# Row attention with residual, then convolution and four-direction selective scan

A Trainium2 kernel in Tile, and a series of changes to it. Each change is traced through the code, then its result is given.

The kernel first normalises `x`, runs masked row attention in blocks of eight rows and writes `x2_d`; a second stage then projects, convolves and writes `xc_d` and `z_d`. The scan takes 128 chunks of 512 tokens in each of four passes, `ORDER = (2, 1, 3, 0)`, with eight groups `g` of four scans `i` per chunk. `prepare`, `store` and `finish` are generators, and `piece` advances them by one `yield` between the scan instructions. TensorE transposes, projects and sums into PSUM pool `sps`, whose tags "mm", `ur`, `dA` and `yp` take 2, 1, 4 and 1 banks; ScalarE evacuates and exponentiates, VectorE scans, GpSimd multiplies. Tile supplies the semaphores and the slots, and `manual_schedule` surrounds the scan.

## The inputs

The reference program's inputs, by name, type and shape:

~~~text
x: float32 [1, 256, 256, 128]
L0_conv_mask: float32 [1, 256, 256]
L0_conv_gamma: float32 [128]
L0_conv_beta: float32 [128]
L0_conv_Wq: float32 [128, 256]
L0_conv_Wk: float32 [128, 256]
L0_conv_Wv: float32 [128, 256]
L0_conv_Wb: float32 [128, 4]
L0_conv_Wu: float32 [128, 256]
L0_conv_bu: float32 [256]
L0_conv_Wo: float32 [256, 128]
L0_conv_bo: float32 [128]
L1_conv_w_in: float32 [512, 128]
L1_conv_conv_w: float32 [256, 1, 3, 3]
L1_conv_conv_b: float32 [256]
L1_conv_x_proj_w: float32 [4, 40, 256]
L1_conv_dt_w: float32 [4, 256, 8]
L1_conv_dt_b: float32 [4, 256]
L1_conv_A_logs: float32 [1024, 16]
L1_conv_Ds: float32 [1024]
L1_conv_ln_w: float32 [256]
L1_conv_ln_b: float32 [256]
L1_conv_w_out: float32 [128, 256]
~~~

## The kernel

This version passes the check below.

~~~python
from contextlib import ExitStack
import concourse.bass as bass
import concourse.tile as tile
from concourse import mybir
from concourse.masks import make_identity
from concourse._compat import with_exitstack
F32 = mybir.dt.float32
BF16 = mybir.dt.bfloat16
AF = mybir.ActivationFunctionType
ALU = mybir.AluOpType
AX = mybir.AxisListType
PSUM = bass.MemoryType.PSUM
DRAM = bass.MemoryType.DRAM
P = 128
S = 256
NT = S * S
D = 128
G = 32
H = 4
C = 64
DI = 256
NS = 16
R = 8
K = 4
T = 512
NCHUNK = NT // T
RB = 8
RS = 16
def rsqrt(nc, out, v, eps, neg_half):
    nc.gpsimd.tensor_scalar(out, v, eps, None, ALU.add)
    nc.gpsimd.tensor_tensor(out, out, neg_half.to_broadcast(list(out.shape)), ALU.pow)
def group_norm_finish(nc, pool, psum, stats, nblk, ones, neg_half):
    agg = pool.tile([P, G, 2], F32, name="gn_agg")
    for g in range(G):
        nc.vector.bn_aggr(agg[:, g, :], stats[:, g, :, :].rearrange("p b s -> p (b s)"))
    mean = pool.tile([P, G], F32, name="gn_mean")
    ps = psum.tile([P, G], F32, name="gn_ps", tag="gn_ps")
    nc.tensor.matmul(ps, ones, agg[:, :, 0], start=True, stop=True)
    nc.vector.tensor_copy(mean, ps)
    var = pool.tile([P, G], F32, name="gn_var")
    nc.vector.tensor_sub(var, agg[:, :, 0], mean)
    nc.vector.tensor_mul(var, var, var)
    nc.vector.tensor_add(var, var, agg[:, :, 1])
    ps2 = psum.tile([P, G], F32, name="gn_ps2", tag="gn_ps")
    nc.tensor.matmul(ps2, ones, var, start=True, stop=True)
    rstd = pool.tile([P, G], F32, name="gn_rstd")
    nc.vector.tensor_copy(rstd, ps2)
    rsqrt(nc, rstd, rstd, 1e-5, neg_half)
    m_row = pool.tile([P, G, D // G], F32, name="gn_m_row")
    r_row = pool.tile([P, G, D // G], F32, name="gn_r_row")
    nc.vector.tensor_copy(m_row, mean.unsqueeze(2).to_broadcast([P, G, D // G]))
    nc.vector.tensor_copy(r_row, rstd.unsqueeze(2).to_broadcast([P, G, D // G]))
    return m_row.rearrange("p g c -> p (g c)"), r_row.rearrange("p g c -> p (g c)")
@with_exitstack
def attention_and_scan_kernel(
    ctx: ExitStack,
    tc: tile.TileContext,
    x,
    mask,
    gamma,
    beta,
    Wq,
    Wk,
    Wv,
    Wb,
    Wu,
    bu,
    Wo,
    bo,
    w_inT,
    conv_w,
    conv_b,
    x_projT,
    dt_wT,
    dt_b,
    A_logs,
    Ds,
    ln_w,
    ln_b,
    w_outT,
    out,
):
    nc = tc.nc
    dram = ctx.enter_context(tc.tile_pool(name="dram", bufs=1, space=DRAM))
    xT_d = dram.tile([D, NT], F32, name="xT_d")
    pb_d = dram.tile([H, NT], F32, name="pb_d")
    x2_d = dram.tile([NT, D], F32, name="x2_d")
    xc_d = dram.tile([NT, DI], F32, name="xc_d")
    z_d = dram.tile([DI, NT], F32, name="z_d")
    y_d = {k: dram.tile([NT, DI], F32, name=f"y{k}_d") for k in (1, 2, 3)}
    const = ctx.enter_context(tc.tile_pool(name="const", bufs=1))
    ident = const.tile([P, P], F32, name="ident")
    make_identity(nc, ident)
    ones = const.tile([P, P], F32, name="ones")
    nc.vector.memset(ones, 1.0 / P)
    neg_half = const.tile([P, 1], F32, name="neg_half")
    nc.vector.memset(neg_half, -0.5)
    front = ExitStack()
    stats2 = front.enter_context(tc.tile_pool(name="gn2", bufs=1)).tile(
        [P, G, S // RB, 6], F32, name="stats2"
    )
    layer0 = ExitStack()
    J = 64
    NBA = NT // (P * J)
    gn1 = layer0.enter_context(tc.tile_pool(name="gn1", bufs=1))
    with tc.tile_pool(name="gx", bufs=3) as gx, tc.tile_pool(
        name="gps", bufs=1, space=PSUM
    ) as gps:
        stats1 = gx.tile([P, G, NBA, 6], F32, name="stats1", bufs=1)
        for b in range(NBA):
            xt = gx.tile([P, J, D], F32, name="xt")
            nc.sync.dma_start(
                xt, x[b * P * J : (b + 1) * P * J, :].rearrange("(p j) c -> p j c", p=P)
            )
            for g in range(G):
                nc.vector.bn_stats(stats1[:, g, b, :], xt[:, :, 4 * g : 4 * g + 4])
        m1, r1 = group_norm_finish(nc, gn1, gps, stats1, NBA, ones, neg_half)
    wl0 = layer0.enter_context(tc.tile_pool(name="wl0", bufs=1))
    wq_s = wl0.tile([D, H * C], F32, name="wq_s")
    wk_s = wl0.tile([D, H * C], F32, name="wk_s")
    wv_s = wl0.tile([D, H * C], F32, name="wv_s")
    wu_s = wl0.tile([D, H * C], F32, name="wu_s")
    wb_s = wl0.tile([D, H], F32, name="wb_s")
    wo_s = wl0.tile([P, 2, D], F32, name="wo_s")
    bo_s = wl0.tile([P, D], F32, name="bo_s")
    bu_s = wl0.tile([P, 2], F32, name="bu_s")
    gamma_s = wl0.tile([D, 1], F32, name="gamma_s")
    beta_s = wl0.tile([D, 1], F32, name="beta_s")
    for t, src in (
        (wb_s, Wb),
        (gamma_s, gamma),
        (beta_s, beta),
        (wq_s, Wq),
        (wk_s, Wk),
        (wv_s, Wv),
        (wu_s, Wu),
        (wo_s, Wo.rearrange("(h p) m -> p h m", p=P)),
        (bo_s, bo.partition_broadcast(P)),
        (bu_s, bu),
    ):
        nc.scalar.dma_start(t, src)
    NSL = 2 * RB
    BT = RB * S
    with tc.tile_pool(name="ln", bufs=3) as ln, tc.tile_pool(
        name="lnps", bufs=3, space=PSUM
    ) as lnps:
        for b in range(S // RB):
            xb = ln.tile([P, NSL, D], F32, name="xb")
            nc.sync.dma_start(
                xb, x[b * BT : (b + 1) * BT, :].rearrange("(s p) c -> p s c", p=P)
            )
            xg = ln.tile([P, NSL, D], F32, name="xg")
            nc.gpsimd.tensor_tensor(
                xg, xb, m1.unsqueeze(1).to_broadcast([P, NSL, D]), ALU.subtract
            )
            nc.vector.tensor_tensor(
                xg, xg, r1.unsqueeze(1).to_broadcast([P, NSL, D]), ALU.mult
            )
            st = ln.tile([P, NSL, 6], F32, name="st")
            mv = ln.tile([P, NSL, 2], F32, name="mv")
            for s in range(NSL):
                nc.vector.bn_stats(st[:, s, :], xg[:, s, :])
            for s in range(NSL):
                nc.vector.bn_aggr(mv[:, s, :], st[:, s, :])
            rs = ln.tile([P, NSL], F32, name="rs")
            rsqrt(nc, rs, mv[:, :, 1], 1e-5, neg_half)
            for s in range(NSL):
                nc.vector.tensor_scalar(
                    xg[:, s, :],
                    xg[:, s, :],
                    mv[:, s, 0:1],
                    rs[:, s : s + 1],
                    ALU.subtract,
                    ALU.mult,
                )
            xT = ln.tile([D, BT], F32, name="xT")
            pb = ln.tile([H, BT], F32, name="pb")
            for q in range(NSL // 4):
                tp = lnps.tile([D, 512], F32, name="tp")
                for j in range(4):
                    nc.tensor.transpose(
                        tp[:, j * P : (j + 1) * P], xg[:, 4 * q + j, :], ident
                    )
                cols = slice(q * 512, (q + 1) * 512)
                nc.scalar.activation(
                    xT[:, cols], tp, AF.Identity, bias=beta_s, scale=gamma_s
                )
                pp = lnps.tile([H, 512], F32, name="pp")
                nc.tensor.matmul(pp, wb_s, xT[:, cols], start=True, stop=True)
                nc.scalar.copy(pb[:, cols], pp)
            nc.sync.dma_start(xT_d[:, b * BT : (b + 1) * BT], xT)
            nc.sync.dma_start(pb_d[:, b * BT : (b + 1) * BT], pb)
    with tc.tile_pool(name="abias", bufs=1) as ab:
        bias = ab.tile([P, 2, H, S], F32, name="bias")
        for h in range(H):
            nc.sync.dma_start(
                bias[:, :, h, :],
                pb_d[h, :].rearrange("(t q v) -> q t v", t=2, q=P),
            )
        mnat = ab.tile([P, 2, S], F32, name="mnat")
        nc.sync.dma_start(mnat, mask.rearrange("(t q) v -> q t v", q=P))
        maskT = ab.tile([P, 2, S], F32, name="maskT")
        with tc.tile_pool(name="mps", bufs=1, space=PSUM) as mps:
            mt = mps.tile([P, 2, S], F32, name="mt")
            for t in range(2):
                for st_ in range(2):
                    nc.tensor.transpose(
                        mt[:, t, st_ * P : (st_ + 1) * P],
                        mnat[:, st_, t * P : (t + 1) * P],
                        ident,
                    )
            nc.vector.tensor_copy(maskT, mt)
        mb = ab.tile([P, 2, S], F32, name="mb")
        nc.vector.tensor_scalar(mb, mnat, 1.0, 1e9, ALU.subtract, ALU.mult)
        for h in range(H):
            nc.vector.tensor_add(bias[:, :, h, :], bias[:, :, h, :], mb)
        with tc.tile_pool(name="ablk", bufs=2) as blk, tc.tile_pool(
            name="arow", bufs=2
        ) as row, tc.tile_pool(name="aps", bufs=2, space=PSUM) as aps:
            for b in range(S // RB):
                xT = blk.tile([D, BT], F32, name="xTa")
                nc.sync.dma_start(xT, xT_d[:, b * BT : (b + 1) * BT])
                xres = blk.tile([P, NSL, D], F32, name="xres")
                nc.sync.dma_start(
                    xres, x[b * BT : (b + 1) * BT, :].rearrange("(s p) c -> p s c", p=P)
                )
                x2 = blk.tile([P, NSL, D], F32, name="x2")
                fu = blk.tile([P, 2, BT], F32, name="fu")
                for q in range(BT // 512):
                    cols = slice(q * 512, (q + 1) * 512)
                    for w in range(2):
                        pj = aps.tile([P, 512], F32, name="pj", tag="pj")
                        nc.tensor.matmul(
                            pj, wu_s[:, w * P : (w + 1) * P], xT[:, cols], start=True, stop=True
                        )
                        nc.scalar.activation(
                            fu[:, w, cols], pj, AF.Sigmoid, bias=bu_s[:, w : w + 1]
                        )
                for q in range(BT // 512):
                    cols = slice(q * 512, (q + 1) * 512)
                    qT = row.tile([P, 2, 512], F32, name="qT")
                    kT = row.tile([P, 2, 512], F32, name="kT")
                    vt = row.tile([P, 4, H * C], F32, name="vt")
                    for w in range(2):
                        pj = aps.tile([P, 512], F32, name="pjq", tag="pj")
                        nc.tensor.matmul(
                            pj, wq_s[:, w * P : (w + 1) * P], xT[:, cols], start=True, stop=True
                        )
                        nc.scalar.mul(qT[:, w, :], pj, C ** (-0.5))
                        pj = aps.tile([P, 512], F32, name="pjk", tag="pj")
                        nc.tensor.matmul(
                            pj, wk_s[:, w * P : (w + 1) * P], xT[:, cols], start=True, stop=True
                        )
                        nc.scalar.copy(kT[:, w, :], pj)
                    for w in range(2):
                        pj = aps.tile([P, 2, H * C], F32, name="pjv", tag="pj")
                        for j in range(2):
                            s0 = q * 512 + (2 * w + j) * P
                            nc.tensor.matmul(
                                pj[:, j, :], xT[:, s0 : s0 + P], wv_s, start=True, stop=True
                            )
                        nc.vector.tensor_copy(vt[:, 2 * w : 2 * w + 2, :], pj)
                    for rr in range(2):
                        r = 2 * q + rr
                        c0 = rr * S
                        mx = row.tile([P, H, 2], F32, name="mx")
                        sm = row.tile([P, H, 2], F32, name="sm")
                        at = row.tile([P, H, 2, S], F32, name="at")
                        for h in range(H):
                            hp = (h % 2) * C
                            sc = aps.tile([P, 2, S], F32, name="sc")
                            for t in range(2):
                                nc.tensor.matmul(
                                    sc[:, t, :],
                                    kT[hp : hp + C, h // 2, c0 + t * P : c0 + (t + 1) * P],
                                    qT[hp : hp + C, h // 2, c0 : c0 + S],
                                    start=True,
                                    stop=True,
                                )
                            nc.vector.tensor_add(at[:, h], sc, bias[:, :, h, :])
                            nc.vector.tensor_reduce(
                                mx[:, h, :], at[:, h], AX.X, ALU.max, negate=True
                            )
                            for t in range(2):
                                nc.scalar.activation(
                                    at[:, h, t, :],
                                    at[:, h, t, :],
                                    AF.Exp,
                                    bias=mx[:, h, t : t + 1],
                                    accum_out=sm[:, h, t : t + 1],
                                )
                        nc.vector.reciprocal(sm, sm)
                        nc.gpsimd.tensor_tensor(
                            at,
                            at,
                            sm.unsqueeze(3).to_broadcast([P, H, 2, S]),
                            ALU.mult,
                        )
                        av = aps.tile([P, 2, S], F32, name="av", tag="av")
                        for h in range(H):
                            hp = (h % 2) * C
                            tp = aps.tile([P, 2, S], F32, name="atp")
                            for t in range(2):
                                for v in range(2):
                                    nc.tensor.transpose(
                                        tp[:, v, t * P : (t + 1) * P],
                                        at[:, h, t, v * P : (v + 1) * P],
                                        ident,
                                    )
                            aT = row.tile([P, 2, S], F32, name="aT", bufs=3)
                            if h % 2 == 0:
                                nc.scalar.copy(aT, tp)
                            else:
                                nc.vector.tensor_copy(aT, tp)
                            for v in range(2):
                                nc.tensor.matmul(
                                    av[hp : hp + C, h // 2, :],
                                    vt[:, 2 * rr + v, h * C : (h + 1) * C],
                                    aT[:, v, :],
                                    start=(v == 0),
                                    stop=(v == 1),
                                )
                        gt = row.tile([P, 2, S], F32, name="gt")
                        nc.vector.tensor_mul(gt, av, fu[:, :, r * S : (r + 1) * S])
                        wo = aps.tile([P, 2, D], F32, name="wo", tag="av")
                        for t in range(2):
                            for w in range(2):
                                nc.tensor.matmul(
                                    wo[:, t, :],
                                    gt[:, w, t * P : (t + 1) * P],
                                    wo_s[:, w, :],
                                    start=(w == 0),
                                    stop=(w == 1),
                                )
                        ob = row.tile([P, 2, D], F32, name="ob")
                        nc.vector.tensor_add(
                            ob, wo, bo_s.unsqueeze(1).to_broadcast([P, 2, D])
                        )
                        for t in range(2):
                            nc.vector.scalar_tensor_tensor(
                                x2[:, 2 * r + t, :],
                                ob[:, t, :],
                                maskT[:, t, b * RB + r : b * RB + r + 1],
                                xres[:, 2 * r + t, :],
                                ALU.mult,
                                ALU.add,
                            )
                for g in range(G):
                    nc.vector.bn_stats(stats2[:, g, b, :], x2[:, :, 4 * g : 4 * g + 4])
                nc.sync.dma_start(
                    x2_d[b * BT : (b + 1) * BT, :].rearrange("(s p) c -> p s c", p=P), x2
                )
    layer0.close()
    with tc.tile_pool(name="cw", bufs=1) as cw, tc.tile_pool(name="cs", bufs=2) as cs:
        win_s = cw.tile([D, 2 * DI], F32, name="win_s")
        nc.scalar.dma_start(win_s, w_inT)
        cw_s = cw.tile([P, 2, 9], F32, name="cw_s")
        nc.scalar.dma_start(cw_s, conv_w)
        cb_s = cw.tile([P, 2], F32, name="cb_s")
        nc.scalar.dma_start(cb_s, conv_b)
        diag = cw.tile([P, 2, 9, P], F32, name="diag")
        for h in range(2):
            for t in range(9):
                nc.vector.tensor_scalar(
                    diag[:, h, t, :], ident, cw_s[:, h, t : t + 1], None, ALU.mult
                )
        m_col = cw.tile([P, 1], F32, name="m_col")
        r_col = cw.tile([P, 1], F32, name="r_col")
        with tc.tile_pool(name="g2", bufs=1) as g2, tc.tile_pool(
            name="g2ps", bufs=1, space=PSUM
        ) as g2ps:
            m2, r2 = group_norm_finish(nc, g2, g2ps, stats2, S // RB, ones, neg_half)
            for col, src in ((m_col, m2), (r_col, r2)):
                tp = g2ps.tile([P, P], F32, name="g2t", tag="g2t")
                nc.tensor.transpose(tp, src, ident)
                nc.vector.tensor_copy(col, tp[:, 0:1])
        cps = tc.tile_pool(name="cps", bufs=2, space=PSUM)
        cp = cps.__enter__()
        W = S + 2
        prev = None
        for i in range(S // RS):
            xi = cs.tile([P, 2, RS + 2, W], F32, name="xi")
            nc.gpsimd.memset(xi[:, :, :, 0:1], 0.0)
            nc.gpsimd.memset(xi[:, :, :, W - 1 : W], 0.0)
            first, last = RS * i + 1, min(RS * i + RS + 1, S)
            if i == 0:
                first = 0
                nc.gpsimd.memset(xi[:, :, 0, :], 0.0)
            else:
                nc.gpsimd.tensor_copy(xi[:, :, 0:2, :], prev[:, :, RS : RS + 2, :])
            if last == S:
                nc.gpsimd.memset(xi[:, :, RS + 1, :], 0.0)
            prev = xi
            r = first
            while r < last:
                nr = min(2, last - r)
                n = nr * S
                toks = slice(r * S, r * S + n)
                xb = cs.tile([P, 4, D], F32, name="xbd", bufs=4)
                nc.sync.dma_start(
                    xb[:, : 2 * nr, :], x2_d[toks, :].rearrange("(s p) c -> p s c", p=P)
                )
                tp = cp.tile([P, 512], F32, name="tpd", tag="tr")
                for j in range(2 * nr):
                    nc.tensor.transpose(tp[:, j * P : (j + 1) * P], xb[:, j, :], ident)
                xn = cs.tile([P, 512], F32, name="xn")
                nc.vector.tensor_scalar(
                    xn[:, :n], tp[:, :n], m_col, r_col, ALU.subtract, ALU.mult
                )
                e = r - (RS * i - 1)
                for h in range(2):
                    pj = cp.tile([P, 512], F32, name="pxi", tag="pj")
                    nc.tensor.matmul(
                        pj[:, :n], win_s[:, h * P : (h + 1) * P], xn[:, :n], start=True, stop=True
                    )
                    nc.vector.tensor_copy(
                        xi[:, h, e : e + nr, 1 : S + 1],
                        pj[:, :n].rearrange("p (r w) -> p r w", w=S),
                    )
                zt = cs.tile([P, 2, 512], F32, name="zt")
                for h in range(2):
                    pj = cp.tile([P, 512], F32, name="pz", tag="pj")
                    nc.tensor.matmul(
                        pj[:, :n],
                        win_s[:, DI + h * P : DI + (h + 1) * P],
                        xn[:, :n],
                        start=True,
                        stop=True,
                    )
                    nc.scalar.activation(zt[:, h, :n], pj[:, :n], AF.Silu)
                nc.sync.dma_start(
                    z_d[:, toks].rearrange("(h p) t -> p h t", p=P), zt[:, :, :n]
                )
                r += nr
            for q in range(RS // 2):
                xct = cs.tile([P, 4, DI], F32, name="xct")
                for h in range(2):
                    pc = cp.tile([P, 2, S], F32, name="pc", tag="pc")
                    for t in range(9):
                        dy, dx = divmod(t, 3)
                        nc.tensor.matmul(
                            pc,
                            diag[:, h, t, :],
                            xi[:, h, 2 * q + dy : 2 * q + dy + 2, dx : dx + S],
                            start=(t == 0),
                            stop=(t == 8),
                        )
                    xcs = cs.tile([P, 512], F32, name="xcs")
                    nc.scalar.activation(
                        xcs,
                        pc.rearrange("p r w -> p (r w)"),
                        AF.Silu,
                        bias=cb_s[:, h : h + 1],
                    )
                    pt = cp.tile([P, 4, P], F32, name="pt", tag="pt")
                    for j in range(4):
                        nc.tensor.transpose(pt[:, j, :], xcs[:, j * P : (j + 1) * P], ident)
                    nc.vector.tensor_copy(xct[:, :, h * P : (h + 1) * P], pt)
                t0 = (RS * i + 2 * q) * S
                nc.sync.dma_start(
                    xc_d[t0 : t0 + 512, :].rearrange("(j p) d -> p j d", p=P), xct
                )
        cps.__exit__(None, None, None)
    front.close()
    NG = DI // 32
    NI = 4
    sw = ctx.enter_context(tc.tile_pool(name="sw", bufs=1))
    xw_in = sw.tile([P, K, 2, R + 2 * NS], F32, name="xw_in")
    nc.scalar.dma_start(xw_in, x_projT)
    dtw_s = sw.tile([R, K, DI], F32, name="dtw_s")
    nc.scalar.dma_start(dtw_s, dt_wT)
    dtb_s = sw.tile([P, K, 2], F32, name="dtb_s")
    nc.scalar.dma_start(dtb_s, dt_b)
    A_s = sw.tile([P, K, 2, 4, NI], F32, name="A_s")
    for j in range(4):
        for q in range(4):
            nc.sync.dma_start(
                A_s[32 * j : 32 * j + 32, :, :, q, :],
                A_logs[32 * q : 32 * q + 32, :, :, NI * j : NI * j + NI],
            )
    nc.scalar.activation(A_s, A_s, AF.Exp)
    nc.vector.tensor_scalar(A_s, A_s, -1.0, None, ALU.mult)
    D_s = sw.tile([P, K, 2], F32, name="D_s")
    nc.scalar.dma_start(D_s, Ds)
    lnw_s = sw.tile([P, 2], F32, name="lnw_s")
    nc.scalar.dma_start(lnw_s, ln_w)
    lnb_s = sw.tile([P, 2], F32, name="lnb_s")
    nc.scalar.dma_start(lnb_s, ln_b)
    wout_s = sw.tile([P, 2, D], F32, name="wout_s")
    nc.scalar.dma_start(wout_s, w_outT)
    gather = sw.tile([P, 32], F32, name="gather")
    nc.vector.tensor_add(gather, ident[:, 0:32], ident[:, 32:64])
    nc.vector.tensor_add(gather, gather, ident[:, 64:96])
    nc.vector.tensor_add(gather, gather, ident[:, 96:128])
    spread = sw.tile([P, 4, 4, 32], F32, name="spread")
    for q in range(4):
        nc.vector.tensor_copy(
            spread[:, q],
            ident[:, 32 * q : 32 * q + 32].unsqueeze(1).to_broadcast([P, 4, 32]),
        )
    neg_one = sw.tile([P, 1], F32, name="neg_one")
    nc.vector.memset(neg_one, -1.0)
    hst = sw.tile([P, NG, NI], F32, name="hst")
    kw = ctx.enter_context(tc.tile_pool(name="kw", bufs=2))
    io = ctx.enter_context(tc.tile_pool(name="io", bufs=2))
    wk = ctx.enter_context(tc.tile_pool(name="wk", bufs=2))
    sd = ctx.enter_context(tc.tile_pool(name="sd", bufs=2, space=DRAM))
    sps = ctx.enter_context(tc.tile_pool(name="sps", bufs=2, space=PSUM))
    ORDER = (2, 1, 3, 0)
    steps = [(k, c * T) for k in ORDER for c in range(NCHUNK)]
    def tokens(ap, k, a):
        if k >= 2:
            a = NT - T - a
        if k % 2 == 0:
            return [ap[a : a + T, :].rearrange("(j p) d -> p j d", p=P)]
        w0 = a // S
        v = ap.rearrange("(i p w) d -> p w i d", p=P, w=S)
        return [v[:, w, :, :] for w in range(w0, w0 + T // S)]
    def weights(k):
        wd = kw.tile([P, 2, DI], F32, name="wd")
        for h in range(2):
            tp = sps.tile([R, P], F32, name="tpw", tag="mm")
            nc.tensor.transpose(tp, xw_in[:, k, h, :R], ident)
            xd = kw.tile([R, P], F32, name="xd")
            nc.scalar.copy(xd, tp)
            pw = sps.tile([P, DI], F32, name="pw", tag="mm")
            nc.tensor.matmul(pw, xd, dtw_s[:, k, :], start=True, stop=True)
            nc.scalar.copy(wd[:, h, :], pw)
        dg = kw.tile([P, 2, P], F32, name="dg")
        for h in range(2):
            nc.scalar.mul(dg[:, h, :], ident, D_s[:, k, h : h + 1])
        return wd, dg
    loaded, prepared, scanned, summed, mats = {}, {}, {}, {}, {}
    def load(q):
        k, a = steps[q]
        xt = io.tile([P, 4, DI], F32, name="xtok")
        src = tokens(xc_d, k, a)
        n = 4 // len(src)
        for w, s in enumerate(src):
            nc.sync.dma_start(xt[:, n * w : n * w + n, :], s)
        loaded[q] = xt
    def prepare(q):
        k, a = steps[q]
        wd, dg = mats[k]
        xt = loaded.pop(q)
        xs = io.tile([P, 2, T], F32, name="xs")
        for h in range(2):
            tp = sps.tile([P, T], F32, name="tps", tag="mm")
            for j in range(4):
                nc.tensor.transpose(
                    tp[:, j * P : (j + 1) * P], xt[:, j, h * P : (h + 1) * P], ident
                )
            yield
            nc.scalar.copy(xs[:, h, ::-1] if k >= 2 else xs[:, h, :], tp)
            yield
        pb = sps.tile([2 * NS, T], F32, name="pb", tag="mm")
        for h in range(2):
            nc.tensor.matmul(
                pb, xw_in[:, k, h, R:], xs[:, h, :], start=(h == 0), stop=(h == 1)
            )
        yield
        bc = io.tile([2 * NS, T], F32, name="bc", bufs=1)
        nc.scalar.copy(bc, pb)
        bc_d = sd.tile([2 * NS, T], F32, name="bc_d")
        nc.sync.dma_start(bc_d, bc)
        yield
        e = io.tile([P, 2, T], F32, name="e", bufs=1)
        delta = io.tile([P, 2, T], F32, name="delta", bufs=1)
        for h in range(2):
            pv = sps.tile([P, T], F32, name="pv", tag="mm")
            for g in range(2):
                nc.tensor.matmul(
                    pv,
                    wd[:, g, h * P : (h + 1) * P],
                    xs[:, g, :],
                    start=(g == 0),
                    stop=(g == 1),
                )
            yield
            nc.scalar.activation(e[:, h, :], pv, AF.Abs, bias=dtb_s[:, k, h : h + 1])
            yield
            nc.scalar.activation(delta[:, h, :], pv, AF.Relu, bias=dtb_s[:, k, h : h + 1])
        yield
        nc.scalar.activation(e, e, AF.Exp, scale=-1.0)
        B_r = io.tile([P, NI, T], F32, name="B_r")
        C_r = io.tile([P, NI, T], F32, name="C_r")
        for m, t in enumerate((B_r, C_r)):
            for j in range(4):
                n = m * NS + NI * j
                nc.sync.dma_start(
                    t[32 * j : 32 * j + 32],
                    bc_d[n : n + NI, :].unsqueeze(0).to_broadcast([32, NI, T]),
                )
        yield
        yield
        lg = io.tile([P, 2, T], F32, name="lg", bufs=1)
        nc.scalar.activation(lg, e, AF.Identity, bias=1.0)
        yield
        yield
        du = io.tile([P, 2, T], F32, name="du")
        nc.scalar.activation(du, lg, AF.Identity, bias=neg_one)
        yield
        nc.gpsimd.tensor_tensor(e, e, du, ALU.subtract)
        yield
        nc.scalar.activation(lg, lg, AF.Ln)
        yield
        yield
        yield
        nc.gpsimd.tensor_tensor(lg, lg, e, ALU.add)
        yield
        yield
        yield
        yield
        nc.gpsimd.tensor_tensor(delta, delta, lg, ALU.add)
        de_d = sd.tile([DI, T], F32, name="de_d")
        nc.sync.dma_start(de_d.rearrange("(h p) t -> p h t", p=P), delta)
        yield
        yield
        yield
        yield
        nc.gpsimd.tensor_tensor(du, delta, xs, ALU.mult)
        prepared[q] = xs, de_d, du, B_r, C_r, dg
    def spread_delta(q, h):
        de_d = prepared[q][1]
        dr = io.tile([P, 4, T], F32, name="dr")
        for j in range(4):
            nc.sync.dma_start(
                dr[32 * j : 32 * j + 32],
                de_d[h * P : (h + 1) * P, :].rearrange("(q c) t -> c q t", c=32),
            )
        return dr
    def spread_du(q, g):
        ur = sps.tile([P, T], F32, name="ur", bufs=1)
        nc.tensor.matmul(
            ur,
            spread[:, g % 4].rearrange("p j c -> p (j c)"),
            prepared[q][2][:, g // 4, :],
            start=True,
            stop=True,
        )
        return ur
    def times_B(q, ur):
        bx = wk.tile([P, NI, T], F32, name="bx", bufs=4)
        nc.vector.tensor_tensor(
            bx, prepared[q][3], ur.unsqueeze(1).to_broadcast([P, NI, T]), ALU.mult
        )
        return bx
    def sums(q, gs, hcs, yp):
        xs, dg = prepared[q][0], prepared[q][5]
        h = gs[0] // 4
        if gs[0] % 4 == 0:
            nc.tensor.matmul(yp, dg[:, h, :], xs[:, h, :], start=True, stop=True)
        for i in range(NI):
            for g, hc in zip(gs, hcs):
                q0 = 32 * (g % 4)
                nc.tensor.matmul(
                    yp[q0 : q0 + 32, :],
                    gather,
                    hc[:, i, :],
                    start=False,
                    stop=True,
                    skip_group_check=True,
                )
            if i == 1:
                yield
    def load_sum(q):
        k, a = steps[q]
        yl = io.tile([P, 4, DI], F32, name="yl")
        src = tokens(y_d[ORDER[ORDER.index(k) - 1]], k, a)
        n = 4 // len(src)
        for w, s in enumerate(src):
            nc.sync.dma_start(yl[:, n * w : n * w + n, :], s)
        return yl
    def add_sum(ps, yl, blocks):
        if yl is not None:
            nc.tensor.matmul(ps, ident, yl, start=True, stop=True, skip_group_check=True)
        for o, yo in blocks:
            if yl is None:
                nc.tensor.transpose(o, yo, ident)
            else:
                nc.tensor.matmul(o, yo, ident, start=False, stop=True, skip_group_check=True)
    def store(q, yo, h):
        k, a = steps[q]
        yt, yl = scanned[q], summed.get(q)
        hs_ = slice(h * P, (h + 1) * P)
        tp = sps.tile([P, 4, P], F32, name="tpy", tag="mm")
        add_sum(
            tp,
            None if yl is None else yl[:, :, hs_],
            [(tp[:, j, :], yo[:, j * P : (j + 1) * P]) for j in range(4)],
        )
        yield
        nc.scalar.copy(yt[:, :, hs_], tp)
        if h == 1:
            dst = tokens(y_d[k], k, a)
            n = 4 // len(dst)
            for w, s in enumerate(dst):
                nc.sync.dma_start(s, yt[:, n * w : n * w + n, :])
            del scanned[q]
            summed.pop(q, None)
    def finish(q, yos):
        a = steps[q][1]
        zt = io.tile([P, 2, T], F32, name="zl", bufs=1)
        nc.sync.dma_start(zt, z_d[:, a : a + T].rearrange("(h p) t -> p h t", p=P))
        xr = io.tile([P, 4, D], F32, name="xr")
        nc.sync.dma_start(xr, x2_d[a : a + T, :].rearrange("(j p) c -> p j c", p=P))
        st = io.tile([P, 4, 6], F32, name="yst")
        mv = io.tile([P, 4, 2], F32, name="ymv")
        yl = summed.pop(q)
        rs = io.tile([P, 4], F32, name="yrs")
        nb = io.tile([P, 4], F32, name="ynb")
        ys = io.tile([P, 4, DI], F32, name="ys", tag="yt")
        yn = io.tile([P, 4, DI], F32, name="yn", tag="yl")
        for g in range(2):
            ps = sps.tile([P, 2, DI], F32, name="ysum", tag="mm")
            add_sum(
                ps,
                yl[:, 2 * g : 2 * g + 2, :],
                [
                    (ps[:, j, h * P : (h + 1) * P], yos[h][:, (2 * g + j) * P : (2 * g + j + 1) * P])
                    for j in range(2)
                    for h in range(2)
                ],
            )
            yield
            nc.scalar.copy(ys[:, 2 * g : 2 * g + 2, :], ps)
            yield
        for j in range(4):
            nc.vector.bn_stats(st[:, j, :], ys[:, j, :])
        for j in range(4):
            nc.vector.bn_aggr(mv[:, j, :], st[:, j, :])
        rsqrt(nc, rs, mv[:, :, 1], 1e-5, neg_half)
        nc.gpsimd.tensor_tensor(nb, mv[:, :, 0], rs, ALU.mult)
        nc.gpsimd.tensor_scalar(nb, nb, -1.0, None, ALU.mult)
        yield
        yield
        yield
        for j in range(4):
            nc.scalar.activation(
                yn[:, j, :],
                ys[:, j, :],
                AF.Identity,
                bias=nb[:, j : j + 1],
                scale=rs[:, j : j + 1],
            )
            if j % 2:
                yield
        gz = io.tile([P, 2, T], F32, name="gz", bufs=1)
        for h in range(2):
            tp = sps.tile([P, T], F32, name="tpz", tag="mm")
            for j in range(4):
                nc.tensor.transpose(
                    tp[:, j * P : (j + 1) * P], yn[:, j, h * P : (h + 1) * P], ident
                )
            yield
            nc.scalar.activation(
                gz[:, h, :], tp, AF.Identity, bias=lnb_s[:, h : h + 1], scale=lnw_s[:, h : h + 1]
            )
            yield
        nc.gpsimd.tensor_tensor(gz, gz, zt, ALU.mult)
        yield
        yield
        yield
        po = sps.tile([P, 4, D], F32, name="po", tag="mm")
        nc.tensor.matmul(po, ident, xr, start=True, stop=True)
        for j in range(4):
            for h in range(2):
                nc.tensor.matmul(
                    po[:, j, :],
                    gz[:, h, j * P : (j + 1) * P],
                    wout_s[:, h, :],
                    start=False,
                    stop=True,
                    skip_group_check=True,
                )
        yield
        xo = io.tile([P, 4, D], F32, name="xo")
        nc.scalar.copy(xo, po)
        nc.sync.dma_start(out[a : a + T, :].rearrange("(j p) c -> p j c", p=P), xo)
    NQ = len(steps)
    all_steps = [(q, g) for q in range(NQ) for g in range(NG)]
    drs, urs, bxs, hcs, yps, yos = {}, {}, {}, {}, {}, {}
    preparing, later, summing = [], [], []
    def piece(*dues):
        for due in dues:
            while due:
                try:
                    next(due[0])
                    return
                except StopIteration:
                    due.pop(0)
    def drain(due):
        while due:
            piece(due)
    def evacuate(q, h):
        yo = wk.tile([P, T], F32, name="yo", bufs=4)
        nc.scalar.copy(yo[:, ::-1] if steps[q][0] >= 2 else yo, yps.pop((q, h)))
        yos[q, h] = yo
        if steps[q][0] == ORDER[-1]:
            if h == 1:
                later.append(finish(q, [yos.pop((q, 0)), yos.pop((q, 1))]))
                del prepared[q]
        else:
            if h == 0:
                scanned[q] = io.tile([P, 4, DI], F32, name="yt")
            later.append(store(q, yos.pop((q, h)), h))
            if h == 1:
                del prepared[q]
    def sum_pair(q, g):
        h = g // 4
        if g % 4 == 1:
            yps[q, h] = sps.tile([P, T], F32, name="yp", bufs=1)
        return sums(q, (g - 1, g), (hcs.pop((q, g - 1)), hcs.pop((q, g))), yps[q, h])
    ctx.enter_context(tc.manual_schedule())
    mats[ORDER[0]] = weights(ORDER[0])
    load(0)
    load(1)
    preparing.append(prepare(0))
    drain(preparing)
    drs[0, 0] = spread_delta(0, 0)
    bxs[0, 0] = times_B(0, spread_du(0, 0))
    urs[0, 1] = spread_du(0, 1)
    preparing.append(prepare(1))
    for _ in range(NI):
        piece(preparing)
    last = None
    for s, (q, g) in enumerate(all_steps):
        k, a = steps[q]
        nxt = all_steps[s + 1] if s + 1 < len(all_steps) else None
        if g == 1:
            drs[q, 1] = spread_delta(q, 1)
        if k != ORDER[0] and g == (1 if a else 5):
            summed[q] = load_sum(q)
        if g == 2 and q + 2 < NQ:
            load(q + 2)
        if g == 4 and q + 2 < NQ and steps[q + 2][1] == 0:
            mats[steps[q + 2][0]] = weights(steps[q + 2][0])
        if g == 7:
            drain(preparing)
            if q + 1 < NQ:
                drs[q + 1, 0] = spread_delta(q + 1, 0)
        dr = drs[q, g // 4][:, g % 4, :]
        hs = bxs.pop((q, g))
        for i in range(NI):
            dA = sps.tile([P, T], F32, name="dA", bufs=4)
            nc.scalar.activation(
                dA, dr, AF.Exp, scale=A_s[:, k, g // 4, g % 4, i : i + 1]
            )
            if i == 1 and last is not None:
                lg, lhs = last
                nc.scalar.copy(hst[:, lg, :], lhs[:, :, T - 1])
            if i == 0 and g == 2 and q:
                evacuate(q - 1, 1)
            if i == 0 and g == 6:
                evacuate(q, 0)
            if i % 2 == 0 and g % 2 == 1:
                if i == 0 and s >= 2:
                    summing.append(sum_pair(*all_steps[s - 2]))
                piece(summing)
            if g == 7 and i == 0 and q + 2 < NQ:
                preparing.append(prepare(q + 2))
            piece(preparing)
            if 2 <= g <= 6 and (i or g > 2):
                piece(later)
            nc.vector.tensor_tensor_scan(
                hs[:, i, :],
                dA,
                hs[:, i, :],
                0.0 if a == 0 else hst[:, g, i : i + 1],
                ALU.mult,
                ALU.add,
            )
            if i == 1 and nxt:
                bxs[nxt] = times_B(nxt[0], urs.pop(nxt))
            if i == 2 and s + 2 < len(all_steps):
                urs[all_steps[s + 2]] = spread_du(*all_steps[s + 2])
        if g % 4 == 3:
            del drs[q, g // 4]
        hc = wk.tile([P, NI, T], F32, name="hc", bufs=4)
        nc.gpsimd.tensor_tensor(hc, hs, prepared[q][4], ALU.mult)
        hcs[q, g] = hc
        last = g, hs
    summing.append(sum_pair(NQ - 1, NG - 1))
    drain(summing)
    evacuate(NQ - 1, 1)
    drain(later)
def kernel(**inputs):
    import numpy as _np
    import concourse.bacc as _bacc
    import concourse.tile as _tile
    from concourse import mybir as _mybir
    from concourse.bass_utils import run_bass_kernel_spmd as _run
    def a0(name):
        return _np.asarray(inputs["L0_conv_" + name])
    def a1(name):
        return _np.asarray(inputs["L1_conv_" + name])
    def cols(v, n):
        return v.reshape((n, P) + v.shape[1:]).swapaxes(0, 1)
    ins = {
        "x": _np.asarray(inputs["x"]).reshape(NT, D),
        "mask": a0("mask").reshape(S, S),
        "gamma": a0("gamma").reshape(D, 1),
        "beta": a0("beta").reshape(D, 1),
        "Wq": a0("Wq"),
        "Wk": a0("Wk"),
        "Wv": a0("Wv"),
        "Wb": a0("Wb"),
        "Wu": a0("Wu"),
        "bu": cols(a0("bu"), 2),
        "Wo": a0("Wo"),
        "bo": a0("bo"),
        "w_inT": a1("w_in").T,
        "conv_w": cols(a1("conv_w").reshape(DI, 9), 2),
        "conv_b": cols(a1("conv_b"), 2),
        "x_projT": a1("x_proj_w").reshape(K, R + 2 * NS, 2, P).transpose(3, 0, 2, 1),
        "dt_wT": a1("dt_w").transpose(2, 0, 1),
        "dt_b": a1("dt_b").reshape(K, 2, P).transpose(2, 0, 1),
        "A_logs": a1("A_logs").reshape(K, 2, P, NS).transpose(2, 0, 1, 3),
        "Ds": a1("Ds").reshape(K, 2, P).transpose(2, 0, 1),
        "ln_w": cols(a1("ln_w"), 2),
        "ln_b": cols(a1("ln_b"), 2),
        "w_outT": cols(a1("w_out").T, 2),
    }
    nc = _bacc.Bacc("TRN2", target_bir_lowering=False, num_devices=1)
    arrays, args = {}, []
    for name, a in ins.items():
        a = _np.ascontiguousarray(a)
        arrays[f"in_{name}_dram"] = a
        args.append(
            nc.dram_tensor(
                f"in_{name}_dram", a.shape, _mybir.dt.from_np(a.dtype), kind="ExternalInput"
            ).ap()
        )
    args.append(nc.dram_tensor("out_0_dram", (NT, D), F32, kind="ExternalOutput").ap())
    with _tile.TileContext(nc) as tc:
        attention_and_scan_kernel(tc, *args)
    r = _run(nc, [arrays], core_ids=[0])
    return r.results[0]["out_0_dram"].reshape(1, S, S, D)
~~~

## The check

Each version is built for the chip and then run in the instruction-level simulator with its race detector on. The run must end, and the outputs must be finite and agree with the reference within bounds. A version can fail by a data race (a PSUM bank conflict among them), a semaphore race, a deadlock, NaN or inf, wrong values, a read of memory that it has not written, or a refusal by the build. The simulator fills memory that was never written with NaN and refuses most reads of bytes that still belong to an earlier tile. Tile gives a tile its slot at its first write; tiles of one tag take their slots in the order in which the code first writes them, while other ready work may be reordered; a deadlock over slots is found when the kernel is built.

## Change 1, to the kernel above

~~~diff
--- before.py
+++ after.py
@@ -482,6 +482,11 @@
     nc.vector.tensor_scalar(A_s, A_s, -1.0, None, ALU.mult)
     D_s = sw.tile([P, K, 2], F32, name="D_s")
     nc.scalar.dma_start(D_s, Ds)
+    for k in range(1, K):
+        nc.vector.tensor_add(D_s[:, 0], D_s[:, 0], D_s[:, k])
+    dg = sw.tile([P, 2, P], F32, name="dg")
+    for h in range(2):
+        nc.vector.tensor_scalar(dg[:, h, :], ident, D_s[:, 0, h : h + 1], None, ALU.mult)
     lnw_s = sw.tile([P, 2], F32, name="lnw_s")
     nc.scalar.dma_start(lnw_s, ln_w)
     lnb_s = sw.tile([P, 2], F32, name="lnb_s")
~~~

The change adds the `D_s` slices for `k` 1 to 3 into `D_s[:, 0]` in place and builds a new `sw` tile `dg` from the result. Two things are to be checked: whether `D_s[:, 0]` holds the values that `weights(0)` needs when it scales `ident`, and whether every `dg` that `sums` reads is the one meant for its pass.

`weights(k)` scales `ident` by `D_s[:, k, h : h + 1]`. After the three adds, `D_s[:, 0]` is the sum of all four slices, while `weights(1)` to `weights(3)` still use their own. Slices 1 to 3 therefore enter the output twice, which is a fault in the values. `sums` unpacks its `dg` from `prepared[q][5]`, a `kw` tile, so each pass keeps its own and nothing reads the new one.

The unread tile still occupies `sw`: [P, 2, P] F32 is 1,024 bytes per partition. With small tiles padded to 32 bytes, `const` holds 1,056 bytes, `sw` 9,376 + 1,024 = 10,400, `kw` 2 × 3,584 = 7,168 and `io` 121,216. That is 139,840. `wk` then asks for four `bx` and four `hc` of 8,192 and four `yo` of 2,048, or 73,728.

The Trainium skill's page "SBUF — State Buffer" leaves about 208 KiB, 212,992 bytes. The total was 212,544 and is now 213,568, so `wk` cannot be placed. Pools are placed while building, before any value is computed.

Verdict: the build refuses it.

Result: the version was refused by the build.

~~~text
ValueError: Not enough space for pool "wk" with 72 kb per partition, max_allocated=0 in MemoryType.SB. There was 71.28125 kb per partition left
  Pool allocated at kernel.py:511
  line 941, in kernel: attention_and_scan_kernel(tc, *args)
~~~

## Change 2, to the kernel above

~~~diff
--- before.py
+++ after.py
@@ -603,14 +603,11 @@
         nc.gpsimd.tensor_tensor(e, e, du, ALU.subtract)
         yield
         nc.scalar.activation(lg, lg, AF.Ln)
-        yield
-        yield
-        yield
+        for _ in range(NI):
+            yield
         nc.gpsimd.tensor_tensor(lg, lg, e, ALU.add)
-        yield
-        yield
-        yield
-        yield
+        for _ in range(NI):
+            yield
         nc.gpsimd.tensor_tensor(delta, delta, lg, ALU.add)
         de_d = sd.tile([DI, T], F32, name="de_d")
         nc.sync.dma_start(de_d.rearrange("(h p) t -> p h t", p=P), delta)
~~~

The change writes two runs of `yield` in `prepare` as loops over `NI`, so the wait after `AF.Ln` has four yields where it had three. Two things are to be checked: whether `prepare` still sets `prepared[q]` before `spread_delta` and `times_B` read it, and whether the single-slot tiles `e`, `delta` and `lg` are released before the next `prepare` first writes them.

`prepare` had 28 yields and now has 29, so its 30th `next` reaches `prepared[q]`. It is appended at `g == 7`, `i == 0`, and `piece(preparing)` gives one call per `i`: four in that group and 24 in groups 0 to 5, so call 30 falls at `g == 6`, `i == 1`. The earliest reader is `spread_du(*all_steps[s + 2])`, at `g == 6`, `i == 2`, one trip later. `spread_delta` and `times_B` for the next step come at `g == 7`, behind `drain(preparing)`. `prepare(0)` is drained at once, and `prepare(1)` gets its first four calls before the loop, the same count.

`drain` precedes each append, so one `prepare` is open at a time. The last uses of `e`, `lg` and `delta` are the two adds, the copy into `de_d` and the `du` product, all issued by call 30. The next `prepare` first writes `e` in call 8, `delta` in call 9 and `lg` in call 14. Those earlier uses wait on nothing it makes, so each single slot is released. The added yield holds no PSUM tile, because `pv` is last read in call 11.

Verdict: it passes the check.

Result: the version passed the check.

## Change 3, to the kernel above

~~~diff
--- before.py
+++ after.py
@@ -707,10 +707,10 @@
         st = io.tile([P, 4, 6], F32, name="yst")
         mv = io.tile([P, 4, 2], F32, name="ymv")
         yl = summed.pop(q)
+        yield
         rs = io.tile([P, 4], F32, name="yrs")
         nb = io.tile([P, 4], F32, name="ynb")
-        ys = io.tile([P, 4, DI], F32, name="ys", tag="yt")
-        yn = io.tile([P, 4, DI], F32, name="yn", tag="yl")
+        yn = io.tile([P, 4, DI], F32, name="yn", tag="yt")
         for g in range(2):
             ps = sps.tile([P, 2, DI], F32, name="ysum", tag="mm")
             add_sum(
@@ -722,29 +722,26 @@
                     for h in range(2)
                 ],
             )
+            js = slice(2 * g, 2 * g + 2)
+            for j in range(2):
+                nc.vector.bn_stats(st[:, 2 * g + j, :], ps[:, j, :])
+            for j in range(2):
+                nc.vector.bn_aggr(mv[:, 2 * g + j, :], st[:, 2 * g + j, :])
+            rsqrt(nc, rs[:, js], mv[:, js, 1], 1e-5, neg_half)
             yield
-            nc.scalar.copy(ys[:, 2 * g : 2 * g + 2, :], ps)
+            nc.vector.scalar_tensor_tensor(
+                nb[:, js], mv[:, js, 0], -1.0, rs[:, js], ALU.mult, ALU.mult
+            )
+            for j in range(2):
+                c = 2 * g + j
+                nc.scalar.activation(
+                    yn[:, c, :],
+                    ps[:, j, :],
+                    AF.Identity,
+                    bias=nb[:, c : c + 1],
+                    scale=rs[:, c : c + 1],
+                )
             yield
-        for j in range(4):
-            nc.vector.bn_stats(st[:, j, :], ys[:, j, :])
-        for j in range(4):
-            nc.vector.bn_aggr(mv[:, j, :], st[:, j, :])
-        rsqrt(nc, rs, mv[:, :, 1], 1e-5, neg_half)
-        nc.gpsimd.tensor_tensor(nb, mv[:, :, 0], rs, ALU.mult)
-        nc.gpsimd.tensor_scalar(nb, nb, -1.0, None, ALU.mult)
-        yield
-        yield
-        yield
-        for j in range(4):
-            nc.scalar.activation(
-                yn[:, j, :],
-                ys[:, j, :],
-                AF.Identity,
-                bias=nb[:, j : j + 1],
-                scale=rs[:, j : j + 1],
-            )
-            if j % 2:
-                yield
         gz = io.tile([P, 2, T], F32, name="gz", bufs=1)
         for h in range(2):
             tp = sps.tile([P, T], F32, name="tpz", tag="mm")
@@ -752,7 +749,6 @@
                 nc.tensor.transpose(
                     tp[:, j * P : (j + 1) * P], yn[:, j, h * P : (h + 1) * P], ident
                 )
-            yield
             nc.scalar.activation(
                 gz[:, h, :], tp, AF.Identity, bias=lnb_s[:, h : h + 1], scale=lnw_s[:, h : h + 1]
             )
~~~

The change drops `ys` from `finish`, takes statistics and the normalisation straight from `ps` in halves, moves `yn` to tag `yt`, and shifts yields. Two things are to be checked: whether every "mm" tile gets a slot while `ps` is held across a yield for `rs` and `nb`, and whether `yn` gets a "yt" slot that `store` no longer needs.

Tag "mm" has two slots. `piece(later)` runs only under `2 <= g <= 6 and (i or g > 2)`, 19 calls a step, and the new `finish` has 11 yields, so 12 calls, ending at `g == 5`. `ps` is written in calls 2 and 4, and its `AF.Identity` reads come in calls 3 and 5, each before the next "mm" tile of `finish`. `prepare` starts at `g == 7` and reads its last `pv` in call 11, at `g == 1`. `weights` is not called once `finish` has begun. `ps` therefore meets no other open "mm" tile. `rs` and `nb` come from `ps` through `st` and `mv`, and from the constant `neg_half`, so nothing they wait on needs the slot back.

Tag "yt" also has two slots. The last `store` of pass 3 issues its transfer from `yt` at `g == 2` of the first step of pass 0, while the first `finish` starts one step later. In pass 0 `evacuate` makes no `scanned` tile, so after that transfer only `yn` uses the tag. Each `yn` is last read by the transposes of calls 6 and 7, before the next step's `finish` writes another.

Verdict: it passes the check.

Result: the version passed the check.

## Change 4, on top of change 2

~~~diff
--- before.py
+++ after.py
@@ -482,6 +482,11 @@
     nc.vector.tensor_scalar(A_s, A_s, -1.0, None, ALU.mult)
     D_s = sw.tile([P, K, 2], F32, name="D_s")
     nc.scalar.dma_start(D_s, Ds)
+    for k in range(1, K):
+        nc.vector.tensor_add(D_s[:, 0], D_s[:, 0], D_s[:, k])
+    dg = sw.tile([P, 2, P], F32, name="dg")
+    for h in range(2):
+        nc.vector.tensor_scalar(dg[:, h, :], ident, D_s[:, 0, h : h + 1], None, ALU.mult)
     lnw_s = sw.tile([P, 2], F32, name="lnw_s")
     nc.scalar.dma_start(lnw_s, ln_w)
     lnb_s = sw.tile([P, 2], F32, name="lnb_s")
@@ -501,7 +506,6 @@
     neg_one = sw.tile([P, 1], F32, name="neg_one")
     nc.vector.memset(neg_one, -1.0)
     hst = sw.tile([P, NG, NI], F32, name="hst")
-    kw = ctx.enter_context(tc.tile_pool(name="kw", bufs=2))
     io = ctx.enter_context(tc.tile_pool(name="io", bufs=2))
     wk = ctx.enter_context(tc.tile_pool(name="wk", bufs=2))
     sd = ctx.enter_context(tc.tile_pool(name="sd", bufs=2, space=DRAM))
@@ -516,21 +520,7 @@
         w0 = a // S
         v = ap.rearrange("(i p w) d -> p w i d", p=P, w=S)
         return [v[:, w, :, :] for w in range(w0, w0 + T // S)]
-    def weights(k):
-        wd = kw.tile([P, 2, DI], F32, name="wd")
-        for h in range(2):
-            tp = sps.tile([R, P], F32, name="tpw", tag="mm")
-            nc.tensor.transpose(tp, xw_in[:, k, h, :R], ident)
-            xd = kw.tile([R, P], F32, name="xd")
-            nc.scalar.copy(xd, tp)
-            pw = sps.tile([P, DI], F32, name="pw", tag="mm")
-            nc.tensor.matmul(pw, xd, dtw_s[:, k, :], start=True, stop=True)
-            nc.scalar.copy(wd[:, h, :], pw)
-        dg = kw.tile([P, 2, P], F32, name="dg")
-        for h in range(2):
-            nc.scalar.mul(dg[:, h, :], ident, D_s[:, k, h : h + 1])
-        return wd, dg
-    loaded, prepared, scanned, summed, mats = {}, {}, {}, {}, {}
+    loaded, prepared, scanned, summed = {}, {}, {}, {}
     def load(q):
         k, a = steps[q]
         xt = io.tile([P, 4, DI], F32, name="xtok")
@@ -541,7 +531,6 @@
         loaded[q] = xt
     def prepare(q):
         k, a = steps[q]
-        wd, dg = mats[k]
         xt = loaded.pop(q)
         xs = io.tile([P, 2, T], F32, name="xs")
         for h in range(2):
@@ -553,32 +542,31 @@
             yield
             nc.scalar.copy(xs[:, h, ::-1] if k >= 2 else xs[:, h, :], tp)
             yield
-        pb = sps.tile([2 * NS, T], F32, name="pb", tag="mm")
+        pb = sps.tile([R + 2 * NS, T], F32, name="pb", tag="mm")
         for h in range(2):
             nc.tensor.matmul(
-                pb, xw_in[:, k, h, R:], xs[:, h, :], start=(h == 0), stop=(h == 1)
-            )
-        yield
-        bc = io.tile([2 * NS, T], F32, name="bc", bufs=1)
+                pb, xw_in[:, k, h, :], xs[:, h, :], start=(h == 0), stop=(h == 1)
+            )
+        yield
+        bc = io.tile([R + 2 * NS, T], F32, name="bc", bufs=1)
         nc.scalar.copy(bc, pb)
         bc_d = sd.tile([2 * NS, T], F32, name="bc_d")
-        nc.sync.dma_start(bc_d, bc)
+        nc.sync.dma_start(bc_d, bc[R:, :])
         yield
         e = io.tile([P, 2, T], F32, name="e", bufs=1)
         delta = io.tile([P, 2, T], F32, name="delta", bufs=1)
+        pvs = []
         for h in range(2):
             pv = sps.tile([P, T], F32, name="pv", tag="mm")
-            for g in range(2):
-                nc.tensor.matmul(
-                    pv,
-                    wd[:, g, h * P : (h + 1) * P],
-                    xs[:, g, :],
-                    start=(g == 0),
-                    stop=(g == 1),
-                )
-            yield
+            nc.tensor.matmul(
+                pv, dtw_s[:, k, h * P : (h + 1) * P], bc[:R, :], start=True, stop=True
+            )
+            pvs.append(pv)
+        yield
+        for h, pv in enumerate(pvs):
             nc.scalar.activation(e[:, h, :], pv, AF.Abs, bias=dtb_s[:, k, h : h + 1])
-            yield
+            if h == 0:
+                yield
             nc.scalar.activation(delta[:, h, :], pv, AF.Relu, bias=dtb_s[:, k, h : h + 1])
         yield
         nc.scalar.activation(e, e, AF.Exp, scale=-1.0)
@@ -592,7 +580,6 @@
                     bc_d[n : n + NI, :].unsqueeze(0).to_broadcast([32, NI, T]),
                 )
         yield
-        yield
         lg = io.tile([P, 2, T], F32, name="lg", bufs=1)
         nc.scalar.activation(lg, e, AF.Identity, bias=1.0)
         yield
@@ -611,12 +598,10 @@
         nc.gpsimd.tensor_tensor(delta, delta, lg, ALU.add)
         de_d = sd.tile([DI, T], F32, name="de_d")
         nc.sync.dma_start(de_d.rearrange("(h p) t -> p h t", p=P), delta)
-        yield
-        yield
-        yield
-        yield
+        for _ in range(NI):
+            yield
         nc.gpsimd.tensor_tensor(du, delta, xs, ALU.mult)
-        prepared[q] = xs, de_d, du, B_r, C_r, dg
+        prepared[q] = xs, de_d, du, B_r, C_r
     def spread_delta(q, h):
         de_d = prepared[q][1]
         dr = io.tile([P, 4, T], F32, name="dr")
@@ -643,10 +628,10 @@
         )
         return bx
     def sums(q, gs, hcs, yp):
-        xs, dg = prepared[q][0], prepared[q][5]
         h = gs[0] // 4
-        if gs[0] % 4 == 0:
-            nc.tensor.matmul(yp, dg[:, h, :], xs[:, h, :], start=True, stop=True)
+        last = steps[q][0] == ORDER[-1]
+        if last and gs[0] % 4 == 0:
+            nc.tensor.matmul(yp, dg[:, h, :], prepared[q][0][:, h, :], start=True, stop=True)
         for i in range(NI):
             for g, hc in zip(gs, hcs):
                 q0 = 32 * (g % 4)
@@ -654,7 +639,7 @@
                     yp[q0 : q0 + 32, :],
                     gather,
                     hc[:, i, :],
-                    start=False,
+                    start=(i == 0 and not last),
                     stop=True,
                     skip_group_check=True,
                 )
@@ -809,7 +794,6 @@
             yps[q, h] = sps.tile([P, T], F32, name="yp", bufs=1)
         return sums(q, (g - 1, g), (hcs.pop((q, g - 1)), hcs.pop((q, g))), yps[q, h])
     ctx.enter_context(tc.manual_schedule())
-    mats[ORDER[0]] = weights(ORDER[0])
     load(0)
     load(1)
     preparing.append(prepare(0))
@@ -830,8 +814,6 @@
             summed[q] = load_sum(q)
         if g == 2 and q + 2 < NQ:
             load(q + 2)
-        if g == 4 and q + 2 < NQ and steps[q + 2][1] == 0:
-            mats[steps[q + 2][0]] = weights(steps[q + 2][0])
         if g == 7:
             drain(preparing)
             if q + 1 < NQ:
~~~

The change applies the summed `D_s` once, in the last pass, and replaces `weights` with a projection through `bc` and `dtw_s`, holding both `pv` tiles at once. Two things are to be checked: whether `start=(i == 0 and not last)` opens each quadrant of `yp` without disturbing another's sum, and whether no other "mm" tile is needed between the `pv` matmuls and their reads.

`yp` is one 2 KiB bank, and each `gather` matmul writes `yp[q0 : q0 + 32, :]`, one full quadrant. In the first three passes the start falls on `i == 0`, and three adding matmuls follow into that quadrant. The Trainium skill's page "PSUM — Partial Sum Buffer" limits the clearing to the bank times the quadrants written, so the other sums keep their bits. In the last pass the `dg` matmul starts all 128 partitions at `gs[0] % 4 == 0`, and every `gather` matmul adds to it.

Both `pv` tiles are written in call 7 of `prepare` and last read in call 9. Calls 1 to 4 fall at `g == 7`, so this spans `g == 0`, `i == 2` to `g == 1`, `i == 0`. Inside the loop `store` and `finish` run only for `g` 2 to 6, and after it no `prepare` is open; `finish` needs 18 of its 19 calls, and `weights` is gone. `pb` was copied to `bc` in call 6, so both "mm" slots are free. `bc[:R, :]` holds the step rows, because `pb` now takes all 40 columns of `xw_in`.

Verdict: it passes the check.

Result: the version passed the check.

## Change 5, on top of change 4

~~~diff
--- before.py
+++ after.py
@@ -639,7 +639,7 @@
                     yp[q0 : q0 + 32, :],
                     gather,
                     hc[:, i, :],
-                    start=(i == 0 and not last),
+                    start=False,
                     stop=True,
                     skip_group_check=True,
                 )
~~~

The change sets `start=False` on every `gather` matmul in `sums`, leaving the `dg` matmul of the last pass as the only one that starts `yp`. Two things are to be checked: whether the first `gather` matmul into each quadrant of `yp` overwrites what lies there in the earlier passes, and whether the `dg` matmul covers all of `yp` before the last pass's `gather` matmuls.

In passes 2, 1 and 3 the `dg` matmul is skipped, since `last` is false. The first instruction into `yp` is then the `gather` matmul for `g` 0, `i` 0, into partitions 0 to 31, with `start=False`. The Trainium skill's page "PSUM — Partial Sum Buffer" says such a matmul adds where the written bit is set and overwrites only where it is clear; nothing here clears the bits.

`cps` has four tags of two bufs, eight banks, and `sps` fills the same eight after `cps.__exit__`. If the tags lie in the order of their first use, `yp`, the last tag of `sps`, lies over a slot of `pt`, the last of `cps`; in any order it lies over a bank that TensorE wrote for a `cps` tile. The convolution's fp32 transposes wrote `pt` on all 128 partitions, and the last one left its 128 columns' bits set. The first `gather` matmul at step 0 therefore reads `pt` bytes as its old sum.

The `dg` matmul does start all 128 partitions and 512 columns in pass 0, so that place holds, but it comes three passes later. A chip would add the stale values too, and until pass 0 each later `yp` would add to the one before it.

Verdict: it reads memory that it has not written, or goes out of bounds.

Result: the version read memory that it had not written, or went out of bounds.

~~~text
RuntimeError: Attempt to read data for psum tensor yp_37564 (id: 5033) accessed memory that's potentially conflicting with
  - pt_37307 (line 455, id: 5004)
~~~
